# A change to a kernel

A Trainium2 kernel in Tile for eight cores. Each change is traced through the code before it is run; then its result is given, and at the end why.

## The inputs

From the reference program:

~~~python
kernel_name = 'mk_prb_d1_jaxref_r4_aa847f'
_drawn_inputs = setup_float32
def setup_float32(seed: int=0):
    np.random.seed(seed)
    _w = jnp.asarray
    def _L0_attn_setup():
        import jax, jax.numpy as jnp
        import numpy as np
        import math
        THETA = 500.0
        SCALE = 1.0
        NUM_HEADS = 16
        def apply_rope(t, theta=THETA, scale=SCALE):
            D = t.shape[-1]
            L = t.shape[-2]
            half = D // 2
            freqs = 1.0 / theta ** (jnp.arange(half, dtype=jnp.float32) / half)
            angles = scale * jnp.arange(L, dtype=jnp.float32)[:, None] * freqs[None, :]
            cos = jnp.cos(angles)
            sin = jnp.sin(angles)
            t1, t2 = (t[..., :half], t[..., half:])
            return jnp.concatenate([t1 * cos - t2 * sin, t1 * sin + t2 * cos], axis=-1)
        key = jax.random.key(0)
        k1, k2, k3 = jax.random.split(key, 3)
        B, L, Dm = (2, 1024, 256)
        x = jax.random.normal(k1, (B, L, Dm), dtype=jnp.float32)
        w_qkv = jax.random.normal(k2, (Dm, 3 * Dm), dtype=jnp.float32) * (1.0 / math.sqrt(Dm))
        b_qkv = jnp.zeros((3 * Dm,), dtype=jnp.float32)
        w_out = jax.random.normal(k3, (Dm, Dm), dtype=jnp.float32) * (1.0 / math.sqrt(Dm))
        b_out = jnp.zeros((Dm,), dtype=jnp.float32)
        return {'x': x, 'w_qkv': w_qkv, 'b_qkv': b_qkv, 'w_out': w_out, 'b_out': b_out}
    _L0_attn_in = _L0_attn_setup()
    def _L0_ffn_setup():
        import jax, jax.numpy as jnp
        import numpy as np
        B, S, D, T = (4, 1024, 256, 8)
        key = jax.random.key(0)
        k1, k2, k3, k4 = jax.random.split(key, 4)
        x = jax.random.normal(k1, (B, S, D), dtype=jnp.float32)
        tile_sigs = jax.random.normal(k2, (T, D), dtype=jnp.float32)
        bound = 1.0 / np.sqrt(D)
        W = jax.random.uniform(k3, (T, D, D), minval=-bound, maxval=bound, dtype=jnp.float32)
        b = jax.random.uniform(k4, (T, D), minval=-bound, maxval=bound, dtype=jnp.float32)
        return {'x': x, 'tile_sigs': tile_sigs, 'W': W, 'b': b}
    _L0_ffn_in = _L0_ffn_setup()
    _d = {'L0_attn_x': _L0_attn_in['x'], 'L0_attn_w_qkv': _L0_attn_in['w_qkv'], 'L0_attn_b_qkv': _L0_attn_in['b_qkv'], 'L0_attn_w_out': _L0_attn_in['w_out'], 'L0_attn_b_out': _L0_attn_in['b_out'], 'L0_ffn_tile_sigs': _L0_ffn_in['tile_sigs'], 'L0_ffn_W': _L0_ffn_in['W'], 'L0_ffn_b': _L0_ffn_in['b']}
    _x0 = _d['L0_attn_x']
    _d['L0_attn_x'] = jax.random.normal(jax.random.fold_in(jax.random.key(0), 1), (2, 2048, 256), dtype=_x0.dtype)
    del _x0
    return _d
def setup_float32(seed=0):
    import zlib
    import numpy as np
    out = dict(_drawn_inputs(seed))
    spreads = {'L0_attn_b_qkv': (0.0, 0.1), 'L0_attn_b_out': (0.0, 0.1)}
    factors = {}
    for name, (base, spread) in spreads.items():
        noise = np.random.default_rng([zlib.crc32(name.encode()), seed]).standard_normal(out[name].shape)
        drawn = base * np.exp(spread * noise) if base else spread * noise
        out[name] = jnp.asarray(drawn.astype(out[name].dtype))
    for name, factor in factors.items():
        out[name] = (out[name] * factor).astype(out[name].dtype)
    return out
def setup_inputs():
    return {k: jnp.asarray(v).astype(jnp.bfloat16) for k, v in setup_float32(0).items()}
~~~

## The kernel

This version passes the check below.

~~~python
import numpy as np
import ml_dtypes
from contextlib import ExitStack
import concourse.bass as bass
import concourse.tile as tile
from concourse import mybir
from concourse.replica_groups import get_cc_xor_peer_info
dt = mybir.dt
A = mybir.AluOpType
AF = mybir.ActivationFunctionType
BF = dt.bfloat16
F32 = dt.float32
PSUM = bass.MemoryType.PSUM
ET = mybir.EngineType
L = 2048
D = 256
H = 16
NCH = 4
QB = 256
SAFE = 57600.0
BLK = ((0, 256), (256, 128), (384, 128))
NB = len(BLK)
def input_shard_spec():
    return {"L0_attn_x": ("core_a", None, None)}
def _rope_table():
    half = 8
    freqs = (1.0 / np.float32(500.0) ** (np.arange(half, dtype=np.float32) / np.float32(half))).astype(np.float32)
    ang = (np.arange(L, dtype=np.float32)[:, None] * freqs[None, :]).astype(np.float32)
    cos, sin = np.cos(ang), np.sin(ang)
    i = np.arange(128) % 8
    blk = (np.arange(128) % 32) // 8
    tab = np.empty((NCH, 128, 512), np.float32)
    for g in range(NCH):
        tok = np.concatenate([g * 512 + 4 * np.arange(128) + j for j in range(4)])
        c, s = cos[tok].T[i], sin[tok].T[i]
        b = blk[:, None]
        tab[g] = np.where(b < 2, c, np.where(b == 2, s, -s))
    return tab.astype(ml_dtypes.bfloat16)
def _rope_sum():
    m = np.zeros((128, 128), np.float32)
    for s in range(4):
        for i in range(8):
            for ob, ibs in ((0, (0, 3)), (1, (1, 2)), (2, (1, 2)), (3, (0, 3))):
                for ib in ibs:
                    m[32 * s + 8 * ib + i, 32 * s + 8 * ob + i] = 1.0
    return m.astype(ml_dtypes.bfloat16)
def kernel(tc, ins, outs):
    nc = tc.nc
    x = ins["L0_attn_x"][0]
    wqkv = ins["L0_attn_w_qkv"]
    bqkv = ins["L0_attn_b_qkv"]
    wout = ins["L0_attn_w_out"]
    bout = ins["L0_attn_b_out"]
    sigs = ins["L0_ffn_tile_sigs"]
    W = ins["L0_ffn_W"]
    fb = ins["L0_ffn_b"]
    out = outs[0]
    tk_d = nc.inline_tensor(_rope_table(), name="ropetab")
    cm = np.zeros((128, 416), np.float32)
    cm[:, 0:128] = np.eye(128)
    cm = cm.astype(ml_dtypes.bfloat16)
    even = (np.arange(128) // 32) % 2 == 0
    cm[:, 128:256] = _rope_sum() * even
    cm[:, 256:384] = _rope_sum() * ~even
    cm[:, 384:416] = (np.arange(128)[:, None] // 32) == (np.arange(32)[None, :] % 4)
    cm_d = nc.inline_tensor(cm, name="cmats")
    im = np.zeros((128, 16), np.float32)
    im[:, 0:8] = np.arange(8)
    im[:, 8] = np.arange(128) % 32 >= 16
    im[:, 10] = 1e-5
    for h in range(4):
        im[:, 12 + h] = np.arange(128) // 32 == h
    iota_d = nc.inline_tensor(im, name="iota8")
    with ExitStack() as es:
        cp = es.enter_context(tc.tile_pool(name="const", bufs=1))
        wk = es.enter_context(tc.tile_pool(name="work", bufs=2))
        pp = es.enter_context(tc.tile_pool(name="pbuf", bufs=7))
        ps = es.enter_context(tc.tile_pool(name="ps", bufs=2, space=PSUM))
        pa = es.enter_context(tc.tile_pool(name="pa", bufs=2, space=PSUM))
        pacc = es.enter_context(tc.tile_pool(name="pacc", bufs=1, space=PSUM))
        def aux(shape=(128, 512), dtype=F32):
            return pa.tile(list(shape), dtype, name="aux", tag="aux")
        es.enter_context(tc.manual_schedule(engines={ET.PE, ET.DVE, ET.Pool, ET.Activation}))
        pid = nc.sync.partition_id()
        xs = [cp.tile([128, 4, D], BF, name=f"xs{g}") for g in range(NCH)]
        tk = [cp.tile([128, 512], BF, name=f"tk{g}") for g in range(NCH)]
        chunk = [(pid + g) % 4 for g in range(NCH)]
        def load_x(g):
            nc.sync.dma_start(out=xs[g][:], in_=x[bass.ds(chunk[g] * 512, 512), :].rearrange("(p j) d -> p j d", j=4))
        def load_tk(g):
            nc.sync.dma_start(out=tk[g][:], in_=tk_d[bass.ds(chunk[g], 1), :, :][0])
        cmt = cp.tile([128, 416], BF, name="cmt")
        ident = cmt[:, 0:128]
        rsum = [cmt[:, 128:256], cmt[:, 256:384]]
        bones = cmt[:, 384:416]
        wq_s = cp.tile([128, 2, 768], BF, name="wq_s")
        bq1 = cp.tile([1, 768], BF, name="bq1")
        im_s = cp.tile([128, 16], F32, name="im_s")
        iota = im_s[:, 0:8]
        load_x(0)
        nc.scalar.dma_start(out=wq_s[:, :, 0:512], in_=wqkv[:, 0:512].rearrange("(c p) n -> p c n", p=128))
        nc.scalar.dma_start(out=bq1[:], in_=bqkv[:].unsqueeze(0))
        nc.scalar.dma_start(out=im_s[:], in_=iota_d[:, :])
        nc.scalar.dma_start(out=cmt[:], in_=cm_d[:, :])
        load_tk(0)
        nc.sync.dma_start(out=wq_s[:, :, 512:768], in_=wqkv[:, 512:768].rearrange("(c p) n -> p c n", p=128))
        warm = cp.tile([128, 512], BF, name="warm")
        nc.vector.memset(warm[:], 1.0)
        ones = cp.tile([128, 128], BF, name="ones_s")
        nc.vector.memset(ones[:], 1.0)
        mhalf = cp.tile([128, 4], F32, name="mhalf")
        nc.gpsimd.memset(mhalf[:], -0.5)
        for g in range(1, NCH):
            load_x(g)
            load_tk(g)
        sg_s = cp.tile([8, D], BF, name="sg_s")
        nc.sync.dma_start(out=sg_s[:], in_=sigs[:, :])
        wo = cp.tile([128, 2, D], BF, name="wo")
        nc.sync.dma_start(out=wo[:], in_=wout[:, :].rearrange("(c p) n -> p c n", p=128))
        w2 = cp.tile([128, 2, 8, D], BF, name="w2")
        for c in range(2):
            nc.sync.dma_start(out=w2[:, c], in_=W[:, c * 128:(c + 1) * 128, :].rearrange("t p e -> p t e"))
        fb9 = cp.tile([128, D], BF, name="fb9")
        ohx = cp.tile([128, 4, 128], BF, name="ohx")
        ohT = cp.tile([128, 4, 128], BF, name="ohT")
        bo1 = cp.tile([1, D], BF, name="bo1")
        vt = [cp.tile([128, 4, H, 32], BF, name=f"vt{g}") for g in range(NCH)]
        kT = [cp.tile([128, 4, 512], BF, name=f"kT{g}") for g in range(NCH)]
        qza = cp.tile([128, 4, 2, 512], BF, name="qza")
        xnT = [cp.tile([128, 2, 512], BF, name=f"xnT{g}") for g in range(NCH)]
        mv0 = cp.tile([128, 4, 2], F32, name="mv0")
        bcol = cp.tile([128, 8], F32, name="bcol")
        wE = cp.tile([128, 2, 2, H, 2, 16], BF, name="wE")
        bE = cp.tile([1, 2, H, 2, 16], BF, name="bE")
        def dup_view(t, off):
            return t[:, off:off + 256].rearrange("p (h i) -> p h i", h=H).unsqueeze(2).to_broadcast([t.shape[0], H, 2, 16])
        for w in range(2):
            nc.gpsimd.tensor_copy(bE[:, w], dup_view(bq1, 256 * w))
        wEf = wE[:].rearrange("p c w h a i -> p c w (h a i)")
        bEf = bE[:].rearrange("p w h a i -> p w (h a i)")
        xnb = [cp.tile([128, 4, D], BF, name=f"xnb{g}") for g in range(NCH)]
        def ln_stats(g, js, mv):
            st = wk.tile([128, 4, 6], F32, name="st")
            for j in js:
                nc.vector.bn_stats(st[:, j], xs[g][:, j])
            for j in js:
                nc.vector.bn_aggr(mv[:, j], st[:, j])
        def ln_pool(g, js, mv):
            a, b = js[0], js[-1] + 1
            n = b - a
            ve = wk.tile([128, 4], F32, name="ve")
            nc.gpsimd.tensor_scalar(ve[:, 0:n], mv[:, a:b, 1], 1.0, 1e-5, A.mult, A.add)
            rstd = wk.tile([128, 4], F32, name="rstd")
            nc.gpsimd.tensor_tensor(rstd[:, 0:n], ve[:, 0:n], mhalf[:, 0:n], A.pow)
            nm = wk.tile([128, 4], F32, name="nm")
            nc.gpsimd.tensor_tensor(nm[:, 0:n], mv[:, a:b, 0], rstd[:, 0:n], A.mult)
            nc.gpsimd.tensor_scalar(nm[:, 0:n], nm[:, 0:n], -1.0, 0.0, A.mult, A.add)
            for i, j in enumerate(js):
                nc.gpsimd.tensor_scalar(xnb[g][:, j], xs[g][:, j], rstd[:, i:i + 1], nm[:, i:i + 1], A.mult, A.add)
        mvg = {g: cp.tile([128, 4, 2], F32, name=f"mvg{g}") for g in range(1, NCH)}
        def ln_steps(g):
            out = [lambda j=j: ln_stats(g, (j,), mvg[g]) for j in range(4)]
            out.append(lambda: (ln_pool(g, range(4), mvg[g]), vones(g)))
            return out
        def transp(dst, src, js):
            n = len(js)
            tp = aux((128, 2, n, 128), BF)
            for c in range(2):
                for i, j in enumerate(js):
                    nc.tensor.transpose(tp[:, c, i], src[:, j, c * 128:(c + 1) * 128], ident)
            nc.vector.tensor_copy(dst[:, :, js[0] * 128:(js[-1] + 1) * 128], tp[:].rearrange("p c j t -> p c (j t)"))
        def proj_k(g, c, t0=0, t1=512):
            kp = aux((128, t1 - t0))
            for dc in range(2):
                nc.tensor.matmul(kp[:], wEf[:, dc, 1, 128 * c:128 * (c + 1)], xnT[g][:, dc, t0:t1], start=dc == 0, stop=dc == 1)
            nc.vector.scalar_tensor_tensor(kT[g][:, c, t0:t1], kp[:], bcol[:, 4 + c:5 + c], tk[g][:, t0:t1], A.add, A.mult)
        qub = {}
        def proj_q(c, b):
            t0, t1 = b * QB, (b + 1) * QB
            qp = aux((128, QB))
            for dc in range(2):
                nc.tensor.matmul(qp[:], wEf[:, dc, 0, 128 * c:128 * (c + 1)], xnT[0][:, dc, t0:t1], start=dc == 0, stop=dc == 1)
            qub[c, b] = cp.tile([128, QB], BF, name=f"qu{c}_{b}")
            nc.vector.scalar_tensor_tensor(qub[c, b][:], qp[:], bcol[:, c:c + 1], tk[0][:, t0:t1], A.add, A.mult)
        def rope_q(c, b, fast=False):
            t0, t1 = b * QB, (b + 1) * QB
            q2 = aux((128, 2, QB))
            for u in range(2):
                nc.tensor.matmul(q2[:, u], rsum[u], qub[c, b][:], start=True, stop=True)
            if fast:
                nc.vector.tensor_copy(qza[:, c, 0, t0:t1], q2[:, 0])
                nc.scalar.copy(qza[:, c, 1, t0:t1], q2[:, 1])
            else:
                nc.vector.tensor_copy(qza[:, c, :, t0:t1], q2[:])
        def proj_v(g, jp):
            vp = aux((128, 2, 256))
            for jj in range(2):
                j = 2 * jp + jj
                for dc in range(2):
                    nc.tensor.matmul(vp[:, jj], xnT[g][:, dc, j * 128:(j + 1) * 128], wq_s[:, dc, 512:768], start=dc == 0, stop=dc == 1)
            (nc.scalar.copy if g == 0 else nc.vector.tensor_copy)(vt[g][:, 2 * jp:2 * jp + 2, :, 0:16], vp[:].rearrange("p j (h i) -> p j h i", h=H))
        def vones(g):
            nc.gpsimd.memset(vt[g][:, :, :, 16:32], 1.0)
        def bias_cols():
            bp = aux((128, 8))
            for w in range(2):
                for c in range(4):
                    nc.tensor.matmul(bp[:, 4 * w + c:4 * w + c + 1], bEf[:, w, 128 * c:128 * (c + 1)], ones[0:1, 0:1], start=True, stop=True)
            nc.vector.tensor_copy(bcol[:], bp[:])
        base = cp.tile([128, 4, D], F32, name="base")
        oh = cp.tile([128, 4, 8], F32, name="oh")
        sT = cp.tile([128, 2, 8], BF, name="sT")
        xT = cp.tile([128, 2, 512], BF, name="xT")
        nmean = cp.tile([128, 4], F32, name="nmean")
        ssum = cp.tile([128, 8], F32, name="ssum")
        sgn = cp.tile([8, D], BF, name="sgn")
        sgl = cp.tile([8, D], BF, name="sgl")
        def ffn_init():
            nc.gpsimd.memset(fb9[:], 0.0)
            nc.gpsimd.memset(ohx[:], 0.0)
            nc.gpsimd.memset(ohx[:, :, 0:1], 1.0)
            nc.sync.dma_start(out=fb9[1:9, :], in_=fb[:, :])
            nc.sync.dma_start(out=bo1[:], in_=bout[:].unsqueeze(0))
            nc.vector.tensor_scalar(sgn[:], sg_s[:], 0.0, None, A.is_gt)
            nc.vector.tensor_scalar(sgl[:], sg_s[:], 0.0, None, A.is_lt)
            nc.vector.tensor_tensor(sgn[:], sgn[:], sgl[:], A.subtract)
        def ffn_sign():
            sp = aux((128, 2, 8), BF)
            for c in range(2):
                nc.tensor.transpose(sp[:, c], sgn[:, c * 128:(c + 1) * 128], ident[0:8, 0:8])
            nc.vector.tensor_copy(sT[:], sp[:])
        scr = cp.tile([128, 4, 8], F32, name="scr")
        m8 = cp.tile([128, 4, 8], F32, name="m8")
        i8 = cp.tile([128, 4, 8], dt.uint32, name="i8")
        fi = cp.tile([128, 4], F32, name="fi")
        def route_a():
            rp = aux((128, 5, 8))
            for c in range(2):
                nc.tensor.matmul(rp[:, 4], ones[:], sT[:, c], start=c == 0, stop=c == 1)
            for j in range(4):
                for c in range(2):
                    nc.tensor.matmul(rp[:, j], xT[:, c, j * 128:(j + 1) * 128], sT[:, c], start=c == 0, stop=c == 1)
            nc.vector.tensor_copy(ssum[:], rp[:, 4])
            nc.vector.tensor_scalar(nmean[:], mv0[:, :, 0], -1.0, None, A.mult)
            for j in range(4):
                nc.vector.scalar_tensor_tensor(scr[:, j], ssum[:], nmean[:, j:j + 1], rp[:, j], A.mult, A.add)
        def route_b():
            for j in range(4):
                nc.vector.max_with_indices(m8[:, j], i8[:, j], scr[:, j])
        def route_c():
            nc.vector.tensor_copy(fi[:], i8[:, :, 0])
            for j in range(4):
                nc.vector.tensor_scalar(oh[:, j], iota, fi[:, j:j + 1], None, A.is_equal)
            nc.vector.tensor_copy(ohx[:, :, 1:9], oh[:])
        def ffn_oht():
            op = aux((128, 4, 128), BF)
            for j in range(4):
                nc.tensor.transpose(op[:, j], ohx[:, j], ident)
            nc.vector.tensor_copy(ohT[:], op[:])
        def ffn_part(j, q):
            yp = aux((128, 2, 256))
            for dc in range(2):
                nc.tensor.matmul(yp[:], xnT[0][:, dc, j * 128:(j + 1) * 128], w2[:, dc, 2 * q:2 * q + 2], start=dc == 0, stop=dc == 1)
            for u in range(2):
                t = 2 * q + u
                prev = xs[0][:, j] if t == 0 else base[:, j]
                nc.vector.scalar_tensor_tensor(base[:, j], yp[:, u], oh[:, j, t:t + 1], prev, A.mult, A.add)
        bvc = cp.tile([128, 2], BF, name="bvc")
        def out_bias_a():
            bvp = aux((128, 2))
            for c in range(2):
                nc.tensor.matmul(bvp[:, c:c + 1], bq1[:, 512 + 128 * c:640 + 128 * c], ones[0:1, 0:1], start=True, stop=True)
            nc.vector.tensor_copy(bvc[:], bvp[:])
        def out_bias_b():
            bop = aux((1, 256))
            for c in range(2):
                nc.tensor.matmul(bop[:], bvc[:, c:c + 1], wo[:, c], start=c == 0, stop=c == 1)
            nc.vector.tensor_tensor(fb9[0:1, :], bop[:], bo1[:], A.add)
        def tiles_of(qn, jp):
            return (2 * jp, 2 * jp + 1) if qn == 256 else (0, 1, 2, 3)
        def attn_unit(b, g, c, jp, sp):
            q0, qn = BLK[b]
            sc = ps.tile([128, 1024], F32, name="slot", tag="slot")
            for t, j in enumerate(tiles_of(qn, jp)):
                for r in range(2):
                    nc.tensor.matmul(
                        sc[:, r * 512 + t * qn:r * 512 + (t + 1) * qn],
                        kT[g][64 * r:64 * r + 64, c, j * 128:(j + 1) * 128],
                        qza[64 * r:64 * r + 64, c, sp, q0:q0 + qn],
                        start=True, stop=True, tile_position=(64 * r, 0))
            p = pp.tile([128, 1024], BF, name="pexp")
            nc.scalar.activation(p[:], sc[:], AF.Exp, scale=0.25)
            return p
        def attn_pv(acc, p2, b, g, c, jp):
            qn = BLK[b][1]
            for t, j in enumerate(tiles_of(qn, jp)):
                for s in range(4):
                    u = s // 2
                    nc.tensor.matmul(
                        acc[32 * s:32 * s + 32, c * qn:(c + 1) * qn],
                        vt[g][:, j, 4 * c + s],
                        p2[s % 2][:, u * 512 + t * qn:u * 512 + (t + 1) * qn],
                        start=(g == 0 and j == 0 and c * qn % 512 == 0),
                        stop=(g == NCH - 1 and j == 3),
                        tile_position=(0, 32 * s), skip_group_check=True)
        oN = {}
        aSb = {}
        def grab(acc, b, c):
            qn = BLK[b][1]
            aSb[b, c] = cp.tile([128, qn], BF, name=f"aS{b}_{c}")
            nc.vector.tensor_copy(aSb[b, c][:], acc[:, c * qn:(c + 1) * qn])
        def norm_c(b, *cs):
            nh = BLK[b][1] // 128
            n = len(cs)
            tp = aux((128, n, nh, 128), BF)
            for i, c in enumerate(cs):
                for h in range(nh):
                    nc.tensor.transpose(tp[:, i, h], aSb[b, c][:, h * 128:(h + 1) * 128], ident)
            rl = wk.tile([128, n, nh, 4], F32, name="rl")
            if cs[0] == 0:
                oN[b] = cp.tile([128, nh, 4, 4, 16], BF, name=f"oN{b}")
            tv = tp[:].rearrange("p n h (s e) -> p (n h s) e", s=4)
            rv_ = rl[:].rearrange("p n h s -> p (n h s)")
            nc.vector.reciprocal(rv_, tv[:, :, 16])
            for i, c in enumerate(cs):
                nc.vector.tensor_tensor(oN[b][:, :, c], tp[:, i].rearrange("p h (s e) -> p h s e", s=4)[:, :, :, 0:16],
                                        rl[:, i].unsqueeze(3).to_broadcast([128, nh, 4, 16]), A.mult)
        oT = {}
        def back_t(b, *ccs):
            nh = BLK[b][1] // 128
            n = len(ccs)
            tp = aux((128, n, nh, 128), BF)
            for i, cc in enumerate(ccs):
                for h in range(nh):
                    nc.tensor.transpose(tp[:, i, h], oN[b][:, h, 2 * cc:2 * cc + 2].rearrange("p c s i -> p (c s i)"), ident)
            if ccs[0] == 0:
                oT[b] = cp.tile([128, 2, nh, 128], BF, name=f"oT{b}")
            nc.vector.tensor_copy(oT[b][:, ccs[0]:ccs[-1] + 1], tp[:])
        res = [cp.tile([128, qn // 128, D], BF, name=f"res{b}") for b, (q0, qn) in enumerate(BLK)]
        recv = [cp.tile([128, 8, qn // 128 * D], BF, name=f"recv{b}") for b, (q0, qn) in enumerate(BLK)]
        ov = out.rearrange("b l d -> (b l) d").rearrange("(r p j) d -> p r j d", r=8, j=4)
        opt = {}
        def out_pre(b, last=False):
            t0, nh = BLK[b][0] // 128, BLK[b][1] // 128
            if last:
                o2 = ps.tile([128, 1024], F32, name="slot", tag="slot")
                opt[b] = [o2[:, 0:256]]
            else:
                o2 = aux((128, nh, 256))
                opt[b] = [o2[:, t] for t in range(nh)]
            for t in range(nh):
                nc.tensor.matmul(opt[b][t], ohT[:, t0 + t], fb9[:], start=True, stop=False)
                for cc in range(2):
                    nc.tensor.matmul(opt[b][t], fbT[b][:, cc, t], wo[:, cc], start=False, stop=False)
                nc.tensor.matmul(opt[b][t], oT[b][:, 0, t], wo[:, 0], start=False, stop=False)
                if not last:
                    nc.tensor.matmul(opt[b][t], oT[b][:, 1, t], wo[:, 1], start=False, stop=True)
        def out_fin(b, last=False):
            t0, nh = BLK[b][0] // 128, BLK[b][1] // 128
            if last:
                nc.tensor.matmul(opt[b][0], oT[b][:, 1, 0], wo[:, 1], start=False, stop=True)
            for t in range(nh):
                nc.vector.tensor_tensor(res[b][:, t], opt[b][t], base[:, t0 + t], A.add)
        fbT = [cp.tile([128, 2, qn // 128, 128], BF, name=f"fbT{b}") for b, (q0, qn) in enumerate(BLK)]
        sq = [cp.tile([128, 4, 512], BF, name=f"sq{g}") for g in range(NCH + 1)]
        nrm = cp.tile([128, NCH + 1], F32, name="nrm")
        kmx = cp.tile([128, 1], F32, name="kmx")
        okc = cp.tile([128, 1], BF, name="okc")
        cnt = cp.tile([1, 1], dt.int32, name="cnt")
        def square_k(g):
            for c in range(4):
                nc.gpsimd.tensor_tensor(sq[g][:, c], kT[g][:, c], kT[g][:, c], A.mult)
        def square_q(b):
            for c in range(4):
                nc.gpsimd.tensor_tensor(sq[NCH][:, c, b * QB:(b + 1) * QB], qub[c, b][:], qub[c, b][:], A.mult)
        def bound(i):
            bp = aux()
            for c in range(4):
                nc.tensor.matmul(bp[32 * c:32 * c + 32, :], bones, sq[i][:, c], start=True, stop=True,
                                 tile_position=(0, 32 * c), skip_group_check=True)
            nc.vector.reduce_max(nrm[:, i:i + 1], bp[:], axis=mybir.AxisListType.X)
        def bound_ok():
            nc.vector.reduce_max(kmx[:], nrm[:, 0:NCH], axis=mybir.AxisListType.X)
            nc.vector.tensor_scalar(okc[:], nrm[:, NCH:NCH + 1], kmx[:], SAFE, A.mult, A.is_le)
        def bound_count():
            fp = aux((1, 1))
            nc.tensor.matmul(fp[:], okc[:], ones[:, 0:1], start=True, stop=True)
            nc.vector.tensor_copy(cnt[:], fp[:])
        def true_max_path(live_p, live_acc):
            fbN = cp.tile([128, 4, 16, 16], BF, name="fbN")
            ks = cp.tile([128, 4, 512], BF, name="ks")
            vs = cp.tile([128, 16, 32], BF, name="vs")
            qs = cp.tile([128, 128], BF, name="qs")
            pT = cp.tile([128, 16, 128], BF, name="pT")
            m2 = cp.tile([128, 4], F32, name="m2")
            with tc.For_i(0, 4) as c:
                with tc.For_i(0, 4) as hs:
                    with tc.For_i(0, 4) as i:
                        for g in range(NCH):
                            nc.scalar.copy(ks[:, g], kT[g][:, bass.ds(c, 1), :][:, 0])
                            nc.vector.tensor_copy(vs[:, 4 * g:4 * g + 4], vt[g][:, :, bass.ds(c * 4 + hs, 1), :][:, :, 0])
                        nc.vector.tensor_tensor(qs[:], qza[:, bass.ds(c, 1), 0, bass.ds(i * 128, 128)][:, 0],
                                                qza[:, bass.ds(c, 1), 1, bass.ds(i * 128, 128)][:, 0], A.add)
                        nc.vector.tensor_scalar(qs[:], qs[:], im_s[:, bass.ds(hs + 12, 1)], None, A.mult)
                        sl = [ps.tile([128, 1024], F32, name="slot", tag="slot") for _ in range(2)]
                        for g in range(NCH):
                            nc.tensor.matmul(sl[g // 2][:, (g % 2) * 512:(g % 2 + 1) * 512], qs[:], ks[:, g], start=True, stop=True)
                        for k in range(2):
                            nc.vector.reduce_max(m2[:, k:k + 1], sl[k][:], axis=mybir.AxisListType.X)
                        nc.vector.reduce_max(m2[:, 2:3], m2[:, 0:2], axis=mybir.AxisListType.X)
                        nc.vector.tensor_scalar(m2[:, 3:4], m2[:, 2:3], -0.25, None, A.mult)
                        for k in range(2):
                            pe = wk.tile([128, 8, 128], BF, name="pe")
                            nc.scalar.activation(pe[:].rearrange("p k t -> p (k t)"), sl[k][:], AF.Exp, bias=m2[:, 3:4], scale=0.25)
                            tp = aux((128, 8, 128), BF)
                            for t in range(8):
                                nc.tensor.transpose(tp[:, t], pe[:, t], ident)
                            nc.vector.tensor_copy(pT[:, 8 * k:8 * k + 8], tp[:])
                        ov_ = aux((128, 32))
                        for t in range(16):
                            nc.tensor.matmul(ov_[:], pT[:, t], vs[:, t], start=t == 0, stop=t == 15)
                        rl = wk.tile([128, 1], F32, name="rlf")
                        nc.vector.reciprocal(rl[:], ov_[:, 16:17])
                        nc.vector.tensor_scalar(fbN[:, bass.ds(i, 1), bass.ds(c * 4 + hs, 1), :][:, 0, 0], ov_[:, 0:16], rl[:], None, A.mult)
            for b, (q0, qn) in enumerate(BLK):
                nh = qn // 128
                tp = aux((128, 2, nh, 128), BF)
                for cc in range(2):
                    for h in range(nh):
                        nc.tensor.transpose(tp[:, cc, h], fbN[:, q0 // 128 + h, 8 * cc:8 * cc + 8].rearrange("p a i -> p (a i)"), ident)
                nc.vector.tensor_copy(fbT[b][:], tp[:])
            nc.vector.memset(qza[:], 0.0)
            for c in range(4):
                nc.vector.tensor_scalar(aSb[0, c][:], warm[:, 0:256], im_s[:, 8:9], None, A.mult)
            for g in range(NCH):
                nc.vector.memset(vt[g][:, :, :, 0:16], 0.0)
            for p in live_p:
                nc.vector.memset(p[:], 1.0)
            nc.vector.tensor_scalar(live_acc, warm[:], im_s[:, 8:9], None, A.mult)
        def send(b):
            t0, nh = BLK[b][0] // 128, BLK[b][1] // 128
            with tc.collective(replica_groups=[list(range(8))], shared_outs=[recv[b][:]], sems=1, stream=f"s{b}") as cc:
                for arm in tc.SwitchCoreId([ET.Pool, ET.SP]):
                    rank = arm.logical % 8
                    node = arm.node_id_4
                    if rank:
                        peer = get_cc_xor_peer_info(arm.logical, rank, node_id_4=node)
                        cc.remote_dma(recv[b][:, rank], res[b][:].rearrange("p t d -> p (t d)"), remote_sem=cc.sems[0],
                                      pid=peer.peer_pid, routing_id=peer.peer_routing_id, dma_engine_mask=peer.peer_dma_mask)
                    else:
                        cc.wait_entry_barrier(synchronizes=[])
                        nc.sync.dma_start(out=ov[:, 0, t0:t0 + nh, :], in_=res[b][:])
                        tot = 0
                        for r in range(1, 8):
                            tot += bin(get_cc_xor_peer_info(arm.logical + r, r, node_id_4=node).peer_dma_mask).count("1")
                        cc.wait_inc(cc.sems[0], tot, acquire=[recv[b][:]])
                        nc.sync.dma_start(out=ov[:, 1:8, t0:t0 + nh, :],
                                          in_=recv[b][:, 1:8].rearrange("p r (t d) -> p r t d", t=nh))
        def warm_up(n):
            wp = aux()
            for _ in range(n):
                nc.tensor.matmul(wp[:], warm[:, 0:128], warm[:], start=True, stop=True)
        sd2 = wk.tile([128, 4], F32, name="sd2")
        nc.scalar.activation(sd2[:, 0:1], warm[:, 0:1], AF.Sqrt)
        warm_up(13)
        for dc in range(2):
            nc.vector.tensor_copy(wE[:, dc, 0], dup_view(wq_s[:, dc], 0))
            nc.scalar.copy(wE[:, dc, 1], dup_view(wq_s[:, dc], 256))
        ln_stats(0, (0, 1), mv0)
        sd = wk.tile([128, 4], F32, name="sd")
        rs0 = wk.tile([128, 4], F32, name="rs0")
        nc.scalar.activation(sd[:, 0:2], mv0[:, 0:2, 1], AF.Sqrt, bias=im_s[:, 10:11])
        ln_stats(0, (2,), mv0)
        def norm0(js):
            nc.vector.reciprocal(rs0[:, js[0]:js[-1] + 1], sd[:, js[0]:js[-1] + 1])
            for j in js:
                nc.vector.tensor_scalar(xnb[0][:, j], xs[0][:, j], mv0[:, j, 0:1], rs0[:, j:j + 1], A.subtract, A.mult)
        norm0((0, 1))
        ln_stats(0, (3,), mv0)
        nc.scalar.activation(sd[:, 2:4], mv0[:, 2:4, 1], AF.Sqrt, bias=im_s[:, 10:11])
        nc.scalar.activation(sd2[:, 2:3], warm[:, 0:1], AF.Exp)
        bias_cols()
        warm_up(2)
        transp(xnT[0], xnb[0], (0, 1))
        ln_stats(1, (0,), mvg[1])
        warm_up(2)
        proj_q(0, 0)
        proj_k(0, 0, 0, 256)
        rope_q(0, 0, True)
        warm_up(1)
        norm0((2, 3))
        vones(0)
        steps = []
        steps.append(lambda: transp(xnT[0], xnb[0], (2, 3)))
        steps.append(lambda: proj_k(0, 0, 256, 512))
        steps.append(lambda: proj_q(1, 0))
        steps.append(lambda: proj_k(0, 1, 0, 256))
        steps.append(lambda: rope_q(1, 0))
        steps.append(lambda: proj_v(0, 0))
        steps.append(lambda: proj_k(0, 1, 256, 512))
        steps.append(lambda: proj_q(2, 0))
        steps.append(lambda: (proj_v(0, 1), rope_q(2, 0)))
        steps.append(lambda: proj_k(0, 2))
        steps.append(lambda: proj_q(3, 0))
        steps.append(lambda: (rope_q(3, 0), proj_k(0, 3)))
        doubles = [(b, g, c, jp) for b in range(NB) for g in range(NCH) for c in range(4) for jp in range(BLK[b][1] // 128)]
        pend = []
        acc = {}
        def acc_of(b):
            if b == 0:
                if 0 not in acc:
                    acc[0] = pacc.tile([128, 1024], F32, name="acc")
                return acc[0]
            if 1 not in acc:
                acc[1] = pacc.tile([128, 1024], F32, name="acc")
            return acc[1][:, 512 * (b - 1):512 * b]
        def retire(item):
            p2, dd = item
            b, g, c, jp = dd
            attn_pv(acc_of(b), p2, *dd)
            if g == NCH - 1 and tiles_of(BLK[b][1], jp)[-1] == 3:
                return lambda: grab(acc_of(b), b, c)
            return None
        units = [(n, sp) for n in range(len(doubles)) for sp in range(2)]
        sched = {}
        def at(u, *fs):
            sched.setdefault(u, []).extend(fs)
        for i in range(16):
            for _ in range((1, 3, 2, 2)[i] if i < 4 else 1):
                if steps:
                    at(i, steps.pop(0))
        at(0, ln_steps(1)[1])
        at(1, ln_steps(1)[2])
        at(3, *ln_steps(1)[3:])
        for g, us in ((2, (12, 14, 16, 18, 18)), (3, (26, 28, 30, 32, 32))):
            for u, f in zip(us, ln_steps(g)):
                at(u, f)
        for g, us in ((1, (11, 13, 15, 21, 25, 17, 19)), (2, (23, 27, 33, 37, 41, 31, 35)), (3, (39, 43, 47, 51, 53, 45, 49))):
            at(us[0], lambda g=g: transp(xnT[g], xnb[g], range(4)))
            for c in range(4):
                at(us[1 + c], lambda g=g, c=c: proj_k(g, c))
            for jp in range(2):
                at(us[5 + jp], lambda g=g, jp=jp: proj_v(g, jp))
        at(20, ffn_init)
        at(29, lambda: transp(xT, xs[0], range(4)))
        at(32, ffn_sign)
        at(34, route_a)
        at(38, route_b)
        at(40, route_c)
        at(42, ffn_oht)
        at(55, lambda: proj_q(0, 1))
        for cn in range(4):
            at(57 + 2 * cn, lambda c=cn: rope_q(c, 1), (lambda c=cn: proj_q(c + 1, 1)) if cn < 3 else out_bias_a)
        at(64, out_bias_b)
        at(68, bound_count)
        def ffn_at(j, us):
            for q, u in enumerate(us):
                at(u, lambda q=q: ffn_part(j, q))
        ffn_at(0, (65, 67, 69, 71))
        ffn_at(1, (73, 81, 83, 85))
        ffn_at(2, (91, 93, 95, 99))
        ffn_at(3, (107, 109, 111, 113))
        at(75, lambda: norm_c(0, 0, 1))
        at(77, lambda: norm_c(0, 2, 3))
        at(79, lambda: back_t(0, 0, 1))
        at(87, lambda: out_pre(0))
        at(89, lambda: (out_fin(0), send(0)))
        at(97, lambda: norm_c(1, 0, 1))
        at(101, lambda: norm_c(1, 2, 3))
        at(103, lambda: back_t(1, 0, 1))
        at(105, lambda: (out_pre(1), out_fin(1), send(1)))
        at(125, lambda: norm_c(2, 0))
        at(127, lambda: norm_c(2, 1))
        at(19, lambda: square_k(0))
        at(33, lambda: square_k(1))
        at(42, lambda: square_k(2))
        at(43, lambda: square_q(0))
        at(54, lambda: square_k(3))
        at(61, lambda: square_q(1))
        at(36, lambda: bound(0))
        at(44, lambda: bound(1))
        at(54, lambda: bound(2))
        at(64, lambda: bound(3))
        at(66, lambda: bound(4), bound_ok)
        at(0, lambda: [nc.gpsimd.memset(t[:], 0.0) for t in fbT])
        def keep_warm():
            wp = aux()
            nc.tensor.matmul(wp[:], warm[:, 0:128], warm[:], start=True, stop=True)
        cur = None
        for un, (n, sp) in enumerate(units):
            dd = doubles[n]
            b, g, c, jp = dd
            p = attn_unit(b, g, c, jp, sp)
            fin = None
            if sp == 0:
                cur = p
                if len(pend) > 1:
                    fin = retire(pend.pop(0))
            else:
                pend.append(((cur, p), dd))
            if fin:
                fin()
            for f in sched.get(un, ()):
                f()
            if sp == 1 and un not in sched and un - 1 not in sched:
                keep_warm()
            if un == 73:
                rv = nc.values_load(cnt[0:1, 0:1], min_val=0, max_val=128)
                with tc.If(rv < 128, preferred_fallthrough_block=False):
                    true_max_path([t for pr, _ in pend for t in pr], acc_of(1))
        retire(pend.pop(0))()
        back_t(2, 0)
        out_pre(2, True)
        norm_c(2, 2)
        retire(pend.pop(0))()
        norm_c(2, 3)
        back_t(2, 1)
        out_fin(2, True)
        send(2)
~~~

## The check

Each version is built for the chip and then run in the instruction-level simulator with its race detector on. The run must end, and the outputs must be finite and agree with the reference within bounds. A version can fail by a data race, a semaphore race, a deadlock, NaN or inf, wrong values, a read of memory that it has not written, or a refusal by the build. The simulator fills memory that was never written with NaN and refuses most reads of bytes that still belong to an earlier tile. Tile gives a tile its slot at its first write; tiles of one tag take their slots in the order in which the code first writes them, while other ready work may be reordered; a deadlock over slots is found when the kernel is built.

## Change 1, to the kernel above

~~~diff
--- before.py
+++ after.py
@@ -97,7 +97,9 @@
         bq1 = cp.tile([1, 768], BF, name="bq1")
         im_s = cp.tile([128, 16], F32, name="im_s")
         iota = im_s[:, 0:8]
-        load_x(0)
+        for hx in range(2):
+            nc.sync.dma_start(out=xs[0][:, 2 * hx:2 * hx + 2],
+                              in_=x[bass.ds(chunk[0] * 512, 512), :].rearrange("(p j) d -> p j d", j=4)[:, 2 * hx:2 * hx + 2])
         nc.scalar.dma_start(out=wq_s[:, :, 0:512], in_=wqkv[:, 0:512].rearrange("(c p) n -> p c n", p=128))
         nc.scalar.dma_start(out=bq1[:], in_=bqkv[:].unsqueeze(0))
         nc.scalar.dma_start(out=im_s[:], in_=iota_d[:, :])
@@ -482,27 +484,13 @@
         bias_cols()
         warm_up(2)
         transp(xnT[0], xnb[0], (0, 1))
-        ln_stats(1, (0,), mvg[1])
         warm_up(2)
+        norm0((2, 3))
         proj_q(0, 0)
         proj_k(0, 0, 0, 256)
+        transp(xnT[0], xnb[0], (2, 3))
         rope_q(0, 0, True)
-        warm_up(1)
-        norm0((2, 3))
         vones(0)
-        steps = []
-        steps.append(lambda: transp(xnT[0], xnb[0], (2, 3)))
-        steps.append(lambda: proj_k(0, 0, 256, 512))
-        steps.append(lambda: proj_q(1, 0))
-        steps.append(lambda: proj_k(0, 1, 0, 256))
-        steps.append(lambda: rope_q(1, 0))
-        steps.append(lambda: proj_v(0, 0))
-        steps.append(lambda: proj_k(0, 1, 256, 512))
-        steps.append(lambda: proj_q(2, 0))
-        steps.append(lambda: (proj_v(0, 1), rope_q(2, 0)))
-        steps.append(lambda: proj_k(0, 2))
-        steps.append(lambda: proj_q(3, 0))
-        steps.append(lambda: (rope_q(3, 0), proj_k(0, 3)))
         doubles = [(b, g, c, jp) for b in range(NB) for g in range(NCH) for c in range(4) for jp in range(BLK[b][1] // 128)]
         pend = []
         acc = {}
@@ -525,13 +513,17 @@
         sched = {}
         def at(u, *fs):
             sched.setdefault(u, []).extend(fs)
-        for i in range(16):
-            for _ in range((1, 3, 2, 2)[i] if i < 4 else 1):
-                if steps:
-                    at(i, steps.pop(0))
-        at(0, ln_steps(1)[1])
-        at(1, ln_steps(1)[2])
-        at(3, *ln_steps(1)[3:])
+        bn = ln_steps(1)
+        at(0, lambda: proj_k(0, 0, 256, 512), lambda: proj_q(1, 0))
+        at(1, lambda: proj_k(0, 1, 0, 256), lambda: rope_q(1, 0, True), bn[0])
+        at(2, lambda: proj_v(0, 0), bn[1])
+        at(3, lambda: proj_k(0, 1, 256, 512), bn[2])
+        at(4, lambda: proj_q(2, 0), bn[3], bn[4])
+        at(5, lambda: proj_v(0, 1))
+        at(6, lambda: rope_q(2, 0), lambda: proj_k(0, 2))
+        at(7, lambda: proj_q(3, 0))
+        at(8, lambda: rope_q(3, 0))
+        at(9, lambda: proj_k(0, 3))
         for g, us in ((2, (12, 14, 16, 18, 18)), (3, (26, 28, 30, 32, 32))):
             for u, f in zip(us, ln_steps(g)):
                 at(u, f)
@@ -556,19 +548,20 @@
         def ffn_at(j, us):
             for q, u in enumerate(us):
                 at(u, lambda q=q: ffn_part(j, q))
-        ffn_at(0, (65, 67, 69, 71))
-        ffn_at(1, (73, 81, 83, 85))
-        ffn_at(2, (91, 93, 95, 99))
-        ffn_at(3, (107, 109, 111, 113))
-        at(75, lambda: norm_c(0, 0, 1))
-        at(77, lambda: norm_c(0, 2, 3))
-        at(79, lambda: back_t(0, 0, 1))
-        at(87, lambda: out_pre(0))
-        at(89, lambda: (out_fin(0), send(0)))
-        at(97, lambda: norm_c(1, 0, 1))
-        at(101, lambda: norm_c(1, 2, 3))
-        at(103, lambda: back_t(1, 0, 1))
-        at(105, lambda: (out_pre(1), out_fin(1), send(1)))
+        ffn_at(0, (65, 67, 69, 75))
+        at(77, lambda: norm_c(0, 0, 1))
+        at(79, lambda: norm_c(0, 2, 3))
+        at(81, lambda: back_t(0, 0, 1))
+        ffn_at(1, (83, 85, 87, 89))
+        at(91, lambda: out_pre(0))
+        at(93, lambda: (out_fin(0), send(0)))
+        ffn_at(2, (95, 97, 99, 101))
+        at(103, lambda: norm_c(1, 0, 1))
+        at(105, lambda: norm_c(1, 2, 3))
+        at(107, lambda: back_t(1, 0, 1))
+        at(109, lambda: out_pre(1))
+        at(111, lambda: (out_fin(1), send(1)))
+        ffn_at(3, (113, 115, 117, 119))
         at(125, lambda: norm_c(2, 0))
         at(127, lambda: norm_c(2, 1))
         at(19, lambda: square_k(0))
~~~

### Trace

1. Hunks in order.
 - Load hunk: `load_x(0)` becomes two sync DMAs into `xs[0][:, 2*hx:2*hx+2]`.
 - Prologue hunk: `ln_stats(1, (0,), mvg[1])` and one `warm_up(1)` go. `norm0((2, 3))` moves up, `transp(xnT[0], xnb[0], (2, 3))` enters before `rope_q(0, 0, True)`, and the `steps` list goes. Buffers: `xnb[0]`, `xnT[0]`, tag `aux` (2 one-bank slots).
 - Schedule hunk: explicit `at(0..9)` for projections and `bn` steps; `rope_q(1, 0)` becomes fast.
 - Tail hunk: `ffn_part`, `norm_c`, `back_t`, `out_pre`, `out_fin`, `send` change units from 65 on.

2. Split load. Each DMA reads `x[...].rearrange("(p j) d -> p j d", j=4)[:, 2*hx:2*hx+2]`, shape [128, 2, 256], into `xs[0]` columns j = 0,1 and then 2,3. The union is all four j, and the two writes share no byte. Partitions remain dim 0 on the SBUF side. The Trainium skill's DMA page says two DMAs through one engine are not ordered, so does a reader trust the first for the second's half? `ln_stats(0, (2,), mv0)` reads `xs[0][:, 2]`, and Tile tracks each access and waits on the DMA that wrote it; `transp(xT, xs[0], ...)` at 29 depends on both. No unwritten j remains.

3. Prologue order. `norm0((2, 3))` needs `sd[:, 2:4]`, written by `nc.scalar.activation(sd[:, 2:4], mv0[:, 2:4, 1], ...)`, which stands above, after `ln_stats(0, (3,), mv0)`. It writes `rs0[:, 2:4]` and `xnb[0][:, 2:4]`. The new `transp` then reads those and fills `xnT[0][:, :, 256:512]`, its slice being `js[0]*128:(js[-1]+1)*128`. Writer precedes reader.

4. Could the `aux` ring lock? Manual scheduling holds PE, DVE, Pool and Activation to written order. Allocations run in this order over the two slots: transp(0,1), warm_up, proj_q, proj_k, transp(2,3), rope_q. The new transp waits for proj_q's `scalar_tensor_tensor`, which precedes the transp's copy on DVE. rope_q waits for proj_k's DVE read, also earlier. Every release is written before the claim that needs it, so there is no cycle.

5. Is each `kT`/`qza` read filled? For b = 0, g = 0 the doubles are (c, jp), two units each:
 - Units 0,1 (c0, jp0): `proj_k(0, 0, 0, 256)` and `rope_q(0, 0, True)` in the prologue.
 - Units 2,3 (c0, jp1): `kT[0][:, 0, 256:512]` from unit 0.
 - Units 4,5 (c1, jp0): proj_q(1) at 0, proj_k first half and rope_q at 1.
 - Units 6,7 (c1, jp1): second half at 3.
 - Units 8 to 11 (c2): proj_q at 4, rope_q and proj_k at 6.
 - Units 12 to 15 (c3): 7, 8, 9.
 Scheduled functions run after `attn_unit` of the same unit, and every producer sits in a strictly earlier unit. Here the old `steps` list loses nothing: its twelve entries all reappear.

6. `vt[0]`. Double n is retired at unit 2(n+2), since `len(pend) > 1` first holds at n = 2. Double 0 (j = 0,1) is retired at unit 4, and `proj_v(0, 0)` is at unit 2. Double 1 (j = 2,3) is retired at unit 6, with `proj_v(0, 1)` at 5. The ones columns come from `vones(0)` in the prologue. Filled in time.

7. `rope_q(1, 0, True)`: VectorE reads `q2[:, 0]` and ScalarE reads `q2[:, 1]` of the same bank. The PSUM page counts read against read in one bank and quadrant as a collision. Does anything order them? Tile's bank tracker serializes any same-bank pair of two engines within a tensor, and `q2` is one tile. The copies write disjoint `qza` halves, and BF16 out to SBUF from fp32 PSUM is legal for both engines. On Activation the copy follows unit 1's Exp, and the PE matmuls it awaits do not await a later Exp. Ordered.

8. Group 1 layer norm. `bn[0]` to `bn[3]` at units 1, 2, 3, 4 write `mvg[1][:, 0..3]`; `bn[4]` at 4 runs `ln_pool` and `vones(1)` after them in list order. The removed `ln_stats(1, (0,), ...)` is exactly `bn[0]`, so j = 0 is not lost. `transp(xnT[1], ...)` is at 11. The `j=j` default binds correctly. Complete before use.

9. Tail, block 0. `base[:, 0]` is built at 65, 67, 69, 75 and `base[:, 1]` at 83 to 89, q ascending, so `t == 0` seeds first. `out_fin(0)` at 93 reads j = 0,1. `grab(0, 3)` occurs at unit 66 (double 31), norm_c at 77 and 79 makes `oN[0]` with `cs[0] == 0` first, back_t at 81 makes `oT[0]`, out_pre is at 91. The conditional at 73 rewrites `aSb[0, c]`, `fbT` and `qza`; its readers (77, 91) remain after it, and all of `aSb[0]` exists by 66.

10. Unit 73 loses `ffn_part(1, 0)`, so `keep_warm` runs there and at 71. Does an unread tile block the loops inside `tc.If`? Its only access is a PE write before the block; its release depends on that write alone. `base[:, 0]` is now half built across the If, yet `true_max_path` touches no `base`, `oh` or `w2`. The live pair list at 73 is still doubles 35 and 36, and `acc_of(1)` has been written since unit 68. Nothing the branch relies on changed.

11. Tail, blocks 1 and 2. Doubles 44 to 47 retire at 92, 94, 96, 98, each grabbing `aSb[1, c]`. norm_c at 103, 105; back_t 107; out_pre 109; out_fin and send 111. `base[:, 2]` finishes at 101, `base[:, 3]` at 119, before the final `out_fin(2, True)`. `norm_c(2, 0)` at 125 follows the grab at 124.

12. Does holding `opt[1]` from 109 to 111 starve `aux`? Unit 110 schedules nothing, and `keep_warm` needs `sp == 1`, so no aux claim falls between. Likewise 91 to 93. In out_pre(0), t = 1's start clears bits in the bank only after t = 0's sum is finished with `stop=True`, so no open partial sum is lost.

13. Sends keep order s0, s1, s2 and their own `recv[b]`. `res[b]` is written just before each. No Pool compute is scheduled after `square_q(1)` at 61, so a later wait there delays no compute.

14. Weighing: every moved producer stays ahead of its reader, slot order stays acyclic, and no new tile enlarges memory. The riskiest new access is the two-engine read of `q2` in `rope_q(1, 0, True)`, closed by Tile's same-bank serialization of the single tile `q2`; next is `xnT[0]` columns 256:512 at unit 0, closed by the prologue `transp(xnT[0], xnb[0], (2, 3))`. The forecast is that the version passes.

Verdict before the run: it passes the check (chance of passing: 90 in 100).

### Result

The version passed the check.

## Why change 1 passed

A near version read memory that it had not written, or went out of bounds:

~~~text
concourse.bass_interp.WorkerFailure: Worker process crashed during simulation: 1 (exit code 1), 2 (exit code 1), 3 (exit code 1), 4 (exit code 1), 5 (exit code 1), 6 (exit code 1), 7 (exit code 1), 8 (exit code 1)
Worker 1 raised RuntimeError: Attempt to read data for sbuf tensor vt0_159 (id: 28) accessed memory that's partially uninitialized
(The other workers' errors are in this exception's `raised`, and on stderr.)
~~~

From that version to this one:

~~~diff
--- before.py
+++ after.py
@@ -520,6 +520,6 @@
         at(3, lambda: proj_k(0, 1, 256, 512), bn[2])
         at(4, lambda: proj_q(2, 0), bn[3], bn[4])
-        at(5, lambda: proj_k(0, 2))
-        at(6, lambda: rope_q(2, 0), lambda: proj_v(0, 1))
+        at(5, lambda: proj_v(0, 1))
+        at(6, lambda: rope_q(2, 0), lambda: proj_k(0, 2))
         at(7, lambda: proj_q(3, 0))
         at(8, lambda: rope_q(3, 0))
~~~

The place that decides it is the first use of `vt[0]`. `attn_pv` reads `vt[g][:, j, 4 * c + s]`, all 32 columns. `vones(0)` fills only columns 16:32; columns 0:16 for j = 2,3 come from `proj_v(0, 1)`.

In the unit loop, `retire(pend.pop(0))` stands before `for f in sched.get(un, ())`, and `len(pend) > 1` first holds at unit 4. Double 0 (j = 0,1) is therefore retired at unit 4 and double 1 (j = 2,3) at unit 6. `at(5, lambda: proj_v(0, 1))` writes the values one unit ahead.

The near version had `proj_k(0, 2)` at 5 and `proj_v(0, 1)` at 6, so in code order double 1's matmuls preceded the write. Its message names `vt0_159` as "partially uninitialized", which fits ones present and values absent; no instruction is named, but outside `true_max_path` only `attn_pv` reads `vt[0]`, and the retire at unit 6 is the only such read written ahead of its values. Moving `proj_k(0, 2)` to 6 leaves no read unfilled: its first reader is unit 8.

The rule comes from the code's order and the message: dependencies follow the written order, so Tile orders a read only behind writes written before it.

On a chip. No chip run of this version is shown, and a pass in the simulator leaves that open.

The trace in hindsight. Step 6 decided it: retires at units 4 and 6, `proj_v` at 2 and 5, recounted and right; it closes exactly the near version's fault.

Step 10 says `base[:, 0]` is "half built" across the If: units 65, 67 and 69 have run, so three of four parts, six of eight experts, are in. The conclusion stands. Step 9 names only 77 and 91 as readers of what the conditional rewrites; `norm_c(0, 2, 3)` at 79 reads `aSb[0, c]` too, and `qza` is read by every `attn_unit`, before the If and again from unit 74. No reader of `aSb[0, c]` or `fbT` moves ahead of the If, so that conclusion also stands.

Step 14 ranks the `q2` read as "the riskiest new access"; the near run shows the risk that bit was `vt[0]`, which step 14 omits. The pass settles the `aux` ring doubt of step 4 for the build; the fallback branch's numbers are not shown by it.

To carry over. When projections are moved between scheduled units of a pipelined attention loop, count the unit at which each delayed retire reads their tile, and check whether scheduled functions run before or after that retire within the unit.
